# A change to a kernel

A Trainium2 kernel in raw Bass. Each change is traced through the code before it is run; then its result is given, and at the end why.

## The inputs

From the reference program:

~~~python
kernel_name = 'mk_lm_tower_d2_tok_ids256_r4_b534eb'
~~~

The reference program's inputs, by name, type and shape:

~~~text
x: int32 [16, 256]
itok_BS_0_63: int32 [16, 256]
L0_tok_move_table: float32 [250, 128]
L0_tok_pp_table: float32 [256, 32]
L0_tok_W: float32 [64, 160]
L0_tok_b: float32 [64]
L0_attn_Wk1: float32 [64, 64]
L0_attn_bk1: float32 [64]
L0_attn_Wk2: float32 [64, 64]
L0_attn_bk2: float32 [64]
L0_attn_Wq1: float32 [64, 64]
L0_attn_bq1: float32 [64]
L0_attn_Wq2: float32 [64, 64]
L0_attn_bq2: float32 [64]
L0_attn_Wv: float32 [64, 64]
L0_attn_bv: float32 [64]
L0_attn_ln_w: float32 [64]
L0_attn_ln_b: float32 [64]
L0_attn_Wo: float32 [64, 64]
L0_attn_bo: float32 [64]
L0_ffn_Wr: float32 [64, 8]
L0_ffn_br: float32 [8]
L0_ffn_ln_g: float32 [8, 64]
L0_ffn_ln_b: float32 [8, 64]
L0_ffn_W1: float32 [8, 64, 256]
L0_ffn_b1: float32 [8, 256]
L0_ffn_W2: float32 [8, 256, 64]
L0_ffn_b2: float32 [8, 64]
L1_attn_Wq: float32 [4, 64, 64]
L1_attn_Wk: float32 [4, 64, 64]
L1_attn_Wv: float32 [4, 64, 64]
L1_attn_Wo: float32 [4, 64, 64]
L1_attn_bo: float32 [4, 64]
L1_attn_ln1_g: float32 [4, 64]
L1_attn_ln1_b: float32 [4, 64]
L1_attn_W1: float32 [4, 64, 256]
L1_attn_b1: float32 [4, 256]
L1_attn_W2: float32 [4, 256, 64]
L1_attn_b2: float32 [4, 64]
L1_attn_ln2_g: float32 [4, 64]
L1_attn_ln2_b: float32 [4, 64]
L1_ffn_Wg: float32 [8, 64]
L1_ffn_bg: float32 [8]
L1_ffn_W1: float32 [8, 256, 64]
L1_ffn_b1: float32 [8, 256]
L1_ffn_W2: float32 [8, 64, 256]
L1_ffn_b2: float32 [8, 64]
~~~

## The kernel

This version passes the check below. Parts that the changes do not touch are left out, as marked.

~~~python
from contextlib import ExitStack
import concourse.bass as bass
from concourse import mybir
ALU = mybir.AluOpType
ACT = mybir.ActivationFunctionType
F32 = mybir.dt.float32
BF16 = mybir.dt.bfloat16
I32 = mybir.dt.int32
AX_X = mybir.AxisListType.X
P = 128
D = 64
S = 256
B = 16
G = 4
U = 2
GC = 512
UC = 1024
UT = 16
E = 8
HID = 256
LAYERS = 4
HEADS = 8
DH = 8
# ... lines 24 to 29 left out
class PsumPlan:
    def __init__(self):
        self.count = [0] * 8
        self.at = {}
        self.body = None
    def add(self, key, bank):
        if self.body is None:
            self.at[key] = (bank, self.count[bank], 0)
            self.count[bank] += 1
        else:
            self.body.append((key, bank))
    def loop(self):
        self.body = []
    def end(self, trips):
        per = [sum(b == bank for _, b in self.body) for bank in range(8)]
        seen = list(self.count)
        for key, bank in self.body:
            self.at[key] = (bank, seen[bank], per[bank])
            seen[bank] += 1
        self.count = [c + trips * p for c, p in zip(self.count, per)]
        self.body = None
def plan_psum():
# ... lines 52 to 57 stand in the diff
        for g in groups:
            plan.add(("xt", t, g), 6 + g % 2)
    transposes(0)
# ... lines 61 to 63 left out
        for kind in range(2):
# ... lines 65 to 73 left out
    for g in range(G):
        plan.add(("o0", g), g % 2)
    def moe(m):
# ... lines 77 to 92 stand in the diff
    for g in range(G):
        plan.add(("q", g), g % 2)
        plan.add(("k", g), 2 + g % 2)
# ... lines 96 to 104 left out
        for hc in range(2):
# ... lines 106 to 111 left out
class Chain:
    def __init__(self, eng, sem):
        self.eng, self.sem, self.n, self.i, self.per = eng, sem, 0, None, 0
# ... lines 115 to 118 left out
    def settle(self):
        self.eng.wait_ge(self.sem, self.n if self.i is None else self.n + self.i * self.per)
    def enter(self, i, per):
        self.i, self.per, self.start = i, per, self.n
    def leave(self, trips):
        assert self.n - self.start == self.per, (self.n - self.start, self.per)
        self.n = self.start + trips * self.per
        self.i = None
def lm_tower(nc, a, out):
    use = plan_psum()
    ctx = ExitStack()
    with ctx:
        def sb(name, shape, dt=F32):
            return ctx.enter_context(nc.sbuf_tensor(name, shape, dt))
        def sem(name):
            return ctx.enter_context(nc.semaphore(name))
        ctx.enter_context(nc.allow_non_contiguous_dma("small vectors and weights, once"))
        bank = [ctx.enter_context(nc.psum_tensor(f"bank{b}", [P, GC], F32)) for b in range(8)]
        Hs = sb("Hs", [P, G * GC])
        Xs = sb("Xs", [P, G * GC])
        Xn = sb("Xn", [P, G * GC])
        Cen = sb("Cen", [P, G * GC])
        Sq = sb("Sq", [P, G * GC])
        XT = sb("XT", [P, G * GC])
        stat = sb("stat", [P, U, 6, UT])
        Ph = sb("Ph", [P, G, 4 * GC])
        tok_i = Ph[:, 0:2, :].rearrange("p a b -> p (a b)").bitcast(I32)
        pp_i = Ph[:, 2:4, :].rearrange("p a b -> p (a b)").bitcast(I32)
# ... lines 147 to 159 stand in the diff
        Qf = Ph[:, 2, UC:2 * UC].rearrange("p (n c) -> p n c", n=2)
        Cm = sb("Cm", [P, 2, 2, P])
        Mm = sb("Mm", [P, 2, 2, P])
        small = sb("small", [P, G, 3, D])
# ... lines 164 to 171 stand in the diff
        iota_f = sb("iota_f", [P, 4])
        epos_i = sb("epos_i", [P, UT], I32)
        epos = sb("epos", [P, UT])
# ... lines 175 to 179 left out
        ppW = sb("ppW", [32, D])
        ppT = sb("ppT", [32, S])
        ppR = sb("ppR", [32, 10])
# ... lines 183 to 190 stand in the diff
        v_ln0 = sb("v_ln0", [P, 2])
# ... lines 192 to 202 stand in the diff
        rows1 = sb("rows1", [P, LAYERS, 2, D])
        psum_full = [sem(f"psum_full{b}") for b in range(8)]
        psum_free = [sem(f"psum_free{b}") for b in range(8)]
        tok_in = [sem(f"tok_in{g}") for g in range(G)]
        tab_in, enc_in, vec_in, l1_in = sem("tab_in"), sem("enc_in"), sem("vec_in"), sem("l1_in")
        attn_w_in, ff_w_in = sem("attn_w_in"), sem("ff_w_in")
        pack_in = [[sem(f"pack_in{m}{s}") for s in range(2)] for m in range(2)]
        out_done = sem("out_done")
        zeros_ready, consts_ready, ident_ready = sem("zeros_ready"), sem("consts_ready"), sem("ident_ready")
        pool_step, dve_step, act_step = sem("pool_step"), sem("dve_step"), sem("act_step")
        tables_ready, onehot_ready = sem("tables_ready"), sem("onehot_ready")
        tab_lhs_ready = sem("tab_lhs_ready")
# ... lines 215 to 221 stand in the diff
        qe_ready, qn_ready = sem("qe_ready"), sem("qn_ready")
        block = ctx.enter_context(nc.Block())
        def full(eng, key, i=0):
            b, n, per = use[key]
            eng.wait_ge(psum_full[b], n + 1 + i * per if per else n + 1)
        def bank_free(key, i=0):
            b, n, per = use[key]
            if n or per:
                nc.tensor.wait_ge(psum_free[b], n + i * per if per else n)
            return bank[b]
        def made(ins, key):
            ins.then_inc(psum_full[use[key][0]], 1)
        def read(ins, key):
            ins.then_inc(psum_free[use[key][0]], 1)
        def ps(key):
            return bank[use[key][0]]
        def ln_no(k, u):
            return 2 * k + u + 1
        def gsl(t, g):
            return t[:, g * GC:(g + 1) * GC]
        def usl(t, u):
            return t[:, u * UC:(u + 1) * UC].rearrange("p (t d) -> p t d", d=D)
        def tiles(t, g):
            return gsl(t, g).rearrange("p (t d) -> p t d", d=D)
        def row(ap, n=E):
            return ap.unsqueeze(1).broadcast_to([P, n, D])
        def wide(ap, n, d=D):
            return ap.unsqueeze(2).broadcast_to([P, n, d])
        @block.sync
        def _(sp):
            sp.dma_start(mtT[:, :], a["move_tableT"]).then_inc(tab_in, 16)
            sp.dma_start(tokW[:, :], a["tok_WT"][0:P, :]).then_inc(tab_in, 16)
            sp.dma_start(ppW[:, :], a["tok_WT"][P:P + 32, :]).then_inc(tab_in, 16)
            sp.dma_start(ppT[:, :], a["pp_tableT"]).then_inc(tab_in, 16)
            sp.dma_start(tokb[0:10, :], a["tok_b"].partition_broadcast(10)).then_inc(tab_in, 16)
            for g in range(G):
                sl = slice(g * UC, (g + 1) * UC)
                sp.dma_start(tok_i[:, sl], a["x"][sl].partition_broadcast(P)).then_inc(tok_in[g], 16)
                sp.dma_start(pp_i[0:10, sl], a["itok"][sl].partition_broadcast(10)).then_inc(tok_in[g], 16)
            def packs(m):
# ... lines 262 to 268 stand in the diff
                        full(sp, ("down", m, s, G - 1), i)
                        src = a[f"pack{m}"][bass.ds(2 * i + 2 + s, 1)].rearrange("e p c -> (e p) c")
# ... lines 271 to 282 stand in the diff
            with sp.Fori(0, LAYERS - 1) as i:
                full(sp, ("m", G - 1), i)
                attn_weights(a["l1_attn"][bass.ds(i + 1, 1)].rearrange("l d (w n) -> (l d) w n", w=4))
                full(sp, ("fdown", G - 1), i)
                ff_weights(a["l1_W1"][bass.ds(i + 1, 1)].rearrange("l d n -> (l d) n"),
# ... lines 288 to 294 stand in the diff
                        src = gsl(Hs, g).rearrange("p (b j k d) -> p b j k d", b=2, j=2, k=2)[:, jb, :, h, :]
                        sp.dma_start(dst, src).then_inc(out_done, 16)
            sp.wait_ge(out_done, 16 * B)
        @block.gpsimd
        def _(pool):
            step = Chain(pool, pool_step)
# ... lines 301 to 311 stand in the diff
            gp.affine_select(out=ident[:, :], in_=ident[:, :], compare_op=ALU.not_equal, fill=1.0, base=0,
                             pattern=[[-1, P]], channel_multiplier=1).then_inc(ident_ready, 1)
            hm = headmask[:, :].rearrange("p (b c) -> p b c", c=DH)
            step(gp.affine_select(out=hm, in_=hm, compare_op=ALU.is_ge, fill=0.0, base=0,
                                  pattern=[[-DH, P // DH], [0, DH]], channel_multiplier=1))
            step.settle()
            step(gp.affine_select(out=hm, in_=hm, compare_op=ALU.is_ge, fill=0.0, base=DH - 1,
                                  pattern=[[DH, P // DH], [0, DH]], channel_multiplier=-1))
            for c in (0, 2):
                tri = causal[:, c * P:(c + 1) * P]
                step(gp.affine_select(out=tri, in_=tri, compare_op=ALU.is_ge, fill=0.0, base=0,
# ... lines 323 to 335 stand in the diff
                step(gp.tensor_copy(lrow[:, :, :].rearrange("p w d -> p (w d)"),
                                    rows1[:, bass.ds(i, 1), :, :].rearrange("p l w d -> p (l w d)")))
                step.settle()
                step.leave(LAYERS)
                for w in range(2):
                    for u in range(U):
# ... lines 342 to 347 stand in the diff
            step = Chain(act, act_step)
# ... lines 349 to 356 stand in the diff
                act.dma_start(bdg[hs, 1, h * E:(h + 1) * E], a["WgT"]).then_inc(enc_in, 16)
                for n in range(2):
                    act.dma_start(v_b2[hs, n:n + 1], a["b_enc2"][n]).then_inc(vec_in, 16)
                    act.dma_start(v_ln0[hs, n:n + 1], a["ln0"][n]).then_inc(vec_in, 16)
                act.dma_start(v_b1[hs, :], a["b_enc1"][h]).then_inc(vec_in, 16)
# ... lines 362 to 369 stand in the diff
            act.dma_start(rows1[:, :, :, :].rearrange("p l w d -> p (l w d)"),
                          a["l1_rows"].partition_broadcast(P)).then_inc(l1_in, 16)
            def square(k, u, i=0):
                act.wait_ge(cen_ready, ln_no(k, u) + i)
                ac.activation(usl(Sq, u), usl(Cen, u), ACT.Square).then_inc(sq_ready, 1)
            def xt_out(t, g, i=0, scale=1.0, bias=0.0):
                full(act, ("xt", t, g), i)
                src = ps(("xt", t, g))
                if t in (0, 2, 3, 12):
                    read2 = ac.copy(gsl(XT, g), src[:, :])
                else:
                    read2 = ac.activation(gsl(XT, g), src[:, :], ACT.Identity, scale=scale, bias=bias)
                read2.then_inc(psum_free[use[("xt", t, g)][0]], 1)
# ... lines 383 to 389 left out
            act.wait_ge(vec_in, VEC_DMAS * 16)
            for g in range(G):
                for h in range(2):
# ... lines 393 to 395 left out
                    read(ac.activation(Gk[:, g % 2, h, :], ps(("enc1", g, h))[:, :], ACT.Gelu,
                                       bias=v_b1[:, 0:1]), ("enc1", g, h))
                for kind in range(2):
                    for h in range(2):
# ... lines 400 to 402 left out
                        read(ac.activation(Ph[:, g, n * GC:(n + 1) * GC], ps(key)[:, :], ACT.Tanh,
                                           bias=v_b2[:, kind:kind + 1]), key)
            for g in range(G):
                act.wait_ge(frac_ready, g + 1)
                ac.activation(Ph[:, g, :], Ph[:, g, :], ACT.Sin, scale=TWO_PI).then_inc(cs_ready, 1)
# ... lines 408 to 416 left out
            def moe(m):
# ... lines 418 to 422 left out
                for u in range(U):
                    if m == 0:
# ... lines 425 to 437 stand in the diff
                                for h in range(2):
# ... lines 439 to 446 stand in the diff
            act.wait_ge(l1_in, L1_DMAS * 16)
            scale = float(DH) ** -0.25
            with act.Fori(0, LAYERS) as i:
# ... lines 450 to 458 left out
                def kexp(g):
                    act.wait_ge(negm_ready, 4 * i + g + 1)
                    for jb in range(2):
                        c = slice(jb * S, (jb + 1) * S)
                        ins = ac.activation(Ke[:, g, c], ps(("k", g))[:, c], ACT.Exp, scale=scale,
                                            bias=ksm[:, g, 1, jb:jb + 1], accum_out=ksm[:, g, 2, jb:jb + 1])
                    read(ins, ("k", g))
                def qexp(g):
                    b, n, per = use[("q", g)]
                    act.wait_ge(psum_free[b], n + 1 + i * per)
# ... lines 469 to 522 left out
        def _(dve):
# ... lines 524 to 545 left out
            for n, (rows, add) in enumerate(((P, None), (122, None), (10, tokb))):
                full(dve, ("table", n))
                src = ps(("table", n))[0:rows, 0:D]
                if add is None:
                    ins = ve.tensor_copy(tf[0:rows, 0, :], src)
                else:
                    ins = ve.tensor_tensor(tf[0:rows, 0, :], src, add[0:rows, :], ALU.add)
                read(ins, ("table", n))
                dve.wait_ge(psum_free[2 + n], 1)
# ... lines 555 to 560 left out
                ins = ve.tensor_tensor(tabs[0:rows, n, 2, :], tf[0:rows, 1, :], tabs[0:rows, n, 1, :], ALU.subtract)
                if n < 2:
                    step(ins)
# ... lines 564 to 569 stand in the diff
                    full(dve, ("embed", g - 2))
                sl = slice(g * UC, (g + 1) * UC)
# ... lines 572 to 578 left out
            def layernorm(k, u, src, dst, i=0, eps=EPS):
# ... lines 580 to 584 left out
                ve.tensor_tensor(usl(Cen, u), usl(src, u), wide(st[:, 1, :], UT), ALU.add).then_inc(cen_ready, 1)
                dve.wait_ge(sq_ready, ln_no(k, u) + i)
# ... lines 587 to 646 left out
            def route_unit(m, u):
                lg, eq, f1, f2, t1, t2 = (route[:, n, :].rearrange("p (t e) -> p t e", e=E) for n in range(6))
                pr = prio[:, :].rearrange("p (t e) -> p t e", e=E)
                for g in (2 * u, 2 * u + 1):
                    full(dve, ("gate", m, g))
                    ins = ve.tensor_tensor(lg[:, (g % 2) * E:(g % 2 + 1) * E, :],
                                           ps(("gate", m, g))[:, 0:8 * E].rearrange("p (t e) -> p t e", e=E),
# ... lines 654 to 672 left out
                ve.tensor_tensor(rt[:, 4 + u, :], rt[:, 0, :], rt[:, 1, :], ALU.subtract).then_inc(gap_ready, 1)
                dve.wait_ge(tanh_ready, 2 * m + u + 1)
                step(ve.tensor_scalar(rt[:, 2, :], rt[:, 6 + u, :], 0.5, 0.5, ALU.mult, ALU.add))
                step(ve.tensor_scalar(rt[:, 3, :], rt[:, 6 + u, :], -0.5, 0.5, ALU.mult, ALU.add))
                step.settle()
# ... lines 678 to 725 stand in the diff
                layernorm(2, u, Hs, Xs)
# ... lines 727 to 735 stand in the diff
                step.enter(i, L1_STEPS)
                def keys_max(g):
# ... lines 738 to 741 left out
                    ve.tensor_scalar(ksm[:, g, 1, :], ksm[:, g, 0, :], -(float(DH) ** -0.25), None,
                                     ALU.mult).then_inc(negm_ready, 1)
                def queries_max(g):
# ... lines 745 to 748 left out
                    ins = ve.tensor_tensor(Qe[:, g, :].rearrange("p (n d) -> p n d", d=DH), q,
# ... lines 750 to 759 left out
                def context_out(g):
                    full(dve, ("ctx", g), i)
                    ins = ve.tensor_tensor(Cm[:, g % 2, :, :], ps(("ctx", g))[:, 0:S].rearrange(
# ... lines 763 to 815 left out
            for u in range(U):
                step(ve.tensor_tensor(usl(Hs, u), usl(Hs, u), usl(Xs, u), ALU.add))
                step.settle()
# ... lines 819 to 824 stand in the diff
        def _(pe):
            te = nc.tensor
            def col(g, j):
                return slice(g * GC + j * P, g * GC + (j + 1) * P)
            def transpose4(key, src, i=0):
                dst = bank_free(key, i)
                for j in range(4):
                    ins = te.transpose(dst[:, j * P:(j + 1) * P], src[:, j * P:(j + 1) * P], ident[:, :])
                made(ins, key)
            def xt(t, k, g, src, i=0, ki=0):
                pe.wait_ge(xn_ready, ln_no(k, g // 2) + ki)
                transpose4(("xt", t, g), gsl(src, g), i)
            def xt_in(t, g, i=0):
                b, n, per = use[("xt", t, g)]
                pe.wait_ge(psum_free[b], n + 1 + i * per if per else n + 1)
            pe.wait_ge(tab_in, 5 * 16)
            pe.wait_ge(tab_lhs_ready, 1)
            for n, (lhs, rhs, rows) in enumerate(((mtT[:, 0:P], tokW, P), (mtT[:, P:250], tokW, 122),
# ... lines 843 to 848 stand in the diff
                pe.wait_ge(onehot_ready, g + 1)
                dst = bank_free(("embed", g))
# ... lines 851 to 860 left out
            for g in range(G):
                xt(0, 0, g, Xs)
            pe.wait_ge(enc_in, 12 * 16)
# ... lines 864 to 881 stand in the diff
                    ins = te.matmul(dst[:, j * P:(j + 1) * P], XT[:, col(g, j)], bd0[:, 0, :], start=True, stop=True)
                made(ins, ("v0", g))
# ... lines 884 to 894 left out
                pe.wait_ge(psum_free[g % 2], use[("v0", g)][1] + 1)
                for h in range(2):
                    for jb in range(2):
                        key = ("score", g, h, jb)
                        b, n, _ = use[key]
                        pe.wait_ge(psum_free[b], n + 1)
# ... lines 901 to 916 left out
            def moe(m):
# ... lines 918 to 922 left out
                for g in range(G):
                    xt_in(2 if m == 0 else 12, g)
                    dst = bank_free(("gate", m, g))
                    for j in range(4):
# ... lines 927 to 964 stand in the diff
                        if n < 7:
                            up((n + 1) // 4, (n + 1) % 4, i)
                        elif not last:
                            up(0, 0, i + 1)
                        down(n // 4, n % 4, i)
                up(0, 0, 0)
# ... lines 971 to 976 stand in the diff
                def t_attn(g):
                    xt("attn", 5, g, Xn, i, 4 * i)
# ... lines 979 to 990 left out
                def sbuf_has(key):
                    b, n, per = use[key]
                    pe.wait_ge(psum_free[b], n + 1 + i * per)
# ... lines 994 to 1052 left out
                def f_up(g):
                    if g == 0:
                        pe.wait_ge(ff_w_in, 48 + 48 * i)
                    xt_in("ffn", g, i)
# ... lines 1057 to 1065 stand in the diff
                        for h in range(2):
                            sbuf_has(("fup", g, hc, h))
                    for j in range(4):
                        for h in range(2):
# ... lines 1070 to 1076 stand in the diff
                xt("ffn", 6, 1, Xn, i, 4 * i)
                f_up(0)
                f_up(1)
# ... lines 1080 to 1082 left out
                xt("ffn", 6, 3, Xn, i, 4 * i)
                f_up(2)
                f_up(3)
# ... lines 1086 to 1092 stand in the diff
    import numpy as np
    import concourse.bacc as bacc
    from concourse.bass_utils import run_bass_kernel_spmd
# ... lines 1096 to 1105 stand in the diff
    l1 = "L1_attn_"
    arrays = {
        "x": n["x"].reshape(-1), "itok": n["itok_BS_0_63"].reshape(-1),
# ... lines 1109 to 1113 left out
        "b_enc1": np.stack([n[t + "bk1"], n[t + "bq1"]])[:, :, None],
        "b_enc2": np.stack([n[t + "bk2"], n[t + "bq2"]])[:, :, None],
        "ln0": np.stack([n[t + "ln_w"], n[t + "ln_b"]])[:, :, None],
# ... lines 1117 to 1125 stand in the diff
        "l1_b1": n[l1 + "b1"].reshape(LAYERS, 2, P).transpose(2, 0, 1),
        "l1_rows": np.stack([n[l1 + "bo"], n[l1 + "b2"]], 1).reshape(-1),
    }
# ... lines 1129 to 1138 left out
~~~

## The check

Each version is built for the chip and then run in the instruction-level simulator with its race detector on. The run must end, and the outputs must be finite and agree with the reference within bounds. A version can fail by a data race, a semaphore race, a deadlock, NaN or inf, wrong values, a read of memory that it has not written, or a refusal by the build. The simulator fills memory that was never written with NaN and refuses most reads of bytes that still belong to an earlier tile.

## Change 1, to the kernel above

~~~diff
--- before.py
+++ after.py
@@ -52,6 +52,7 @@
     plan = PsumPlan()
     for n in range(3):
         plan.add(("table", n), 2 + n)
+    plan.add(("b1", 0), 5)
     for g in range(G):
         plan.add(("embed", g), g % 2)
     def transposes(t, groups=range(G)):
@@ -77,16 +78,21 @@
         transposes(2 if m == 0 else 12)
         for g in range(G):
             plan.add(("gate", m, g), 4 + g % 2)
-        if m == 0:
-            transposes(3)
+        for g in range(G):
+            for k in range(2):
+                plan.add(("xs", m, g, k), 2 * (g % 2) + k)
+            plan.add(("ct", m, g), 6 + g % 2)
         plan.loop()
         for s in range(2):
             for g in range(G):
                 for hc in range(2):
                     for h in range(2):
                         plan.add(("up", m, s, g, hc, h), 2 * hc + h)
+                plan.add(("wb", m, s, g), 6 + g % 2)
                 plan.add(("down", m, s, g), 4 + g % 2)
         plan.end(E // 2)
+        for g in range(G):
+            plan.add(("at", m, g), 6 + g % 2)
     moe(0)
     plan.loop()
     transposes("attn")
@@ -147,13 +153,16 @@
         onehot = sb("onehot", [P, 2, 3, UC], BF16)
         ppstep = sb("ppstep", [16, 2, UC])
         Gk = sb("Gk", [P, 2, 2, GC])
-        Turn = sb("Turn", [P, 4 * GC])
+        Turn = Sq
         Sc = sb("Sc", [P, 2, 4, 384])
         Vt = sb("Vt", [P, G, GC])
         Hd = sb("Hd", [P, 2, 2, 2, GC])
-        Xe = Ph[:, 3, 0:UC].rearrange("p (n c) -> p n c", n=2)
+        Xs2 = Ph[:, 0:2, :].rearrange("p a b -> p (a b)").bitcast(BF16).rearrange("p (k c) -> p k c", k=2)
+        X3 = Ph[:, 2:4, :].rearrange("p a b -> p (a b)").bitcast(BF16)[:, 0:G * E * 3 * D].rearrange(
+            "p (t n d) -> p t n d", n=3, d=D)
+        w1all = Hd[0:D, :, :, :, :].rearrange("p a b c d -> p (a b c d)")[:, 0:E * HID]
         Tmp = sb("Tmp", [P, GC])
-        Wgt = sb("Wgt", [P, GC])
+        Wb = sb("Wb", [P, 2, GC])
         Qe = Ph[:, 0, :].rearrange("p (n c) -> p n c", n=G)
         Ke = Ph[:, 1, :].rearrange("p (n c) -> p n c", n=G)
         Kt = Ph[:, 2, 0:UC].rearrange("p (n c) -> p n c", n=2)
@@ -164,8 +173,15 @@
         ksm = sb("ksm", [P, G, 4, 2])
         route = sb("route", [P, 8, UT * E])
         rt = sb("rt", [P, 8, UT])
-        comb = sb("comb", [P, G, E, E])
+        comb = sb("comb", [P, 16, 16])
+        combr = sb("combr", [P, 16, 16])
+        comb3 = sb("comb3", [P, 16, 3, 16], BF16)
+        CT = sb("CT", [P, G * GC], BF16)
         ident = sb("ident", [P, P])
+        identb = sb("identb", [P, P], BF16)
+        select = sb("select", [P, E, P], BF16)
+        selcur = sb("selcur", [P, 2, P], BF16)
+        onescol = sb("onescol", [P, 1])
         headmask = sb("headmask", [P, P])
         causal = sb("causal", [P, 384])
         iota_i = sb("iota_i", [P, 1], I32)
@@ -183,8 +199,8 @@
         tokb = sb("tokb", [16, D])
         tf = sb("tf", [P, 3, D])
         tabs = sb("tabs", [P, 3, 3, D], BF16)
-        w_enc1 = sb("w_enc1", [P, P])
-        w_enc2 = sb("w_enc2", [P, P])
+        w_enc1 = sb("w_enc1", [P, 2, P])
+        w_enc2 = sb("w_enc2", [P, 2, P])
         bd0 = sb("bd0", [P, 2, P])
         v_b1 = sb("v_b1", [P, 1])
         v_b2 = sb("v_b2", [P, 2])
@@ -192,11 +208,16 @@
         rows0 = sb("rows0", [P, 2, D])
         bdg = sb("bdg", [P, 2, 2 * E])
         rowg = sb("rowg", [P, 2, E])
-        rowb2 = sb("rowb2", [P, 2, E, D])
-        PK = 256 + 128 + 4
+        b2col = sb("b2col", [P, 2, E])
+        b1all = sb("b1all", [P, 2, E, 2])
+        b1cur = sb("b1cur", [P, 2, 2])
+        blnT = sb("blnT", [D, E])
+        PK = 256 + 128 + 1
         pack = sb("pack", [P, 2, PK])
+        wf = sb("wf", [P, 2, HID])
+        w3 = sb("w3", [P, 2, 3, HID], BF16)
         bd1 = sb("bd1", [P, 4, P])
-        ff = sb("ff", [P, 256 + 128])
+        ff = sb("ff", [P, 2 * HID + P])
         lvecs = sb("lvecs", [P, LAYERS, 6])
         lvec = sb("lvec", [P, 6])
         lrow = sb("lrow", [P, 2, D])
@@ -215,7 +236,8 @@
         cen_ready, sq_ready, xn_ready = sem("cen_ready"), sem("sq_ready"), sem("xn_ready")
         frac_ready, cs_ready, hx_ready = sem("frac_ready"), sem("cs_ready"), sem("hx_ready")
         gap_ready, tanh_ready = sem("gap_ready"), sem("tanh_ready")
-        xe_ready = sem("xe_ready")
+        w3_ready, split_ready, comb_ready = sem("w3_ready"), sem("split_ready"), sem("comb_ready")
+        at_zero, b1_in = sem("at_zero"), sem("b1_in")
         acc_done = sem("acc_done")
         bias_added = sem("bias_added")
         negm_ready = sem("negm_ready")
@@ -262,7 +284,7 @@
                 for s in range(2):
                     if m == 1:
                         full(sp, ("down", 0, s, G - 1), E // 2 - 1)
-                    w = PK if m == 0 else PK - 2
+                    w = PK if m == 0 else PK - 1
                     sp.dma_start(pack[:, s, 0:w], a[f"pack{m}"][s]).then_inc(pack_in[m][s], 16)
                 with sp.Fori(0, E // 2 - 1) as i:
                     for s in range(2):
@@ -271,12 +293,15 @@
                         sp.dma_start(pack[:, s, 0:w], src).then_inc(pack_in[m][s], 16)
             def ff_weights(src_ff, src_w2):
                 for h in range(2):
-                    sp.dma_start(ff[h * D:(h + 1) * D, 0:HID], src_ff).then_inc(ff_w_in, 16)
-                sp.dma_start(ff[:, HID:HID + P].rearrange("p (c d) -> p c d", c=2),
+                    sp.dma_start(ff[h * D:(h + 1) * D, h * HID:(h + 1) * HID], src_ff).then_inc(ff_w_in, 16)
+                sp.dma_start(ff[:, 2 * HID:2 * HID + P].rearrange("p (c d) -> p c d", c=2),
                              src_w2.rearrange("(c p) d -> p c d", c=2)).then_inc(ff_w_in, 16)
             def attn_weights(src):
                 for h in range(2):
                     sp.dma_start(bd1[h * D:(h + 1) * D, :, h * D:(h + 1) * D], src).then_inc(attn_w_in, 16)
+            sp.dma_start(w1all, a["w1all"]).then_inc(b1_in, 16)
+            sp.dma_start(blnT[:, :], a["blnT"]).then_inc(b1_in, 16)
+            sp.wait_ge(zeros_ready, 1)
             packs(0)
             attn_weights(a["l1_attn"][0].rearrange("d (w n) -> d w n", w=4))
             ff_weights(a["l1_W1"][0], a["l1_W2"][0])
@@ -288,7 +313,8 @@
                            a["l1_W2"][bass.ds(i + 1, 1)].rearrange("l d n -> (l d) n"))
             packs(1)
             for g in range(G):
-                sp.wait_ge(acc_done, 2 * E * G - G + g + 1)
+                b, n, _ = use[("at", 1, g)]
+                sp.wait_ge(psum_free[b], n + 1)
                 for h in range(2):
                     for jb in range(2):
                         dst = out[4 * g + 2 * h + jb].rearrange("(j p) d -> p j d", p=P)
@@ -301,11 +327,18 @@
             gp = nc.gpsimd
             gp.memset(bd0[:, :, :], 0.0)
             gp.memset(bdg[:, :, :], 0.0)
+            gp.memset(w_enc1[:, :, :], 0.0)
+            gp.memset(w_enc2[:, :, :], 0.0)
+            gp.memset(ff[:, :], 0.0)
+            gp.memset(comb3[:, :, :, :], 0.0)
+            gp.memset(CT[:, :], 0.0)
+            gp.memset(onescol[:, :], 1.0)
             gp.memset(bd1[:, :, :], 0.0).then_inc(zeros_ready, 1)
             step(gp.iota(iota_i[:, :], [[0, 1]], base=0, channel_multiplier=1))
             step(gp.iota(epos_i[:, :], [[0, 4], [P, 2], [0, 2]], base=1, channel_multiplier=1))
             step(gp.iota(prio_i[:, :], [[0, UT], [-1, E]], base=E, channel_multiplier=0))
             step(gp.memset(ident[:, :], 0.0))
+            step(gp.memset(select[:, :, :], 0.0))
             step(gp.memset(headmask[:, :], 1.0))
             step(gp.memset(causal[:, :], 1.0))
             step.settle()
@@ -323,13 +356,48 @@
                                       pattern=[[1, P]], channel_multiplier=-1))
             step(gp.tensor_copy(iota_f[:, 0:1], iota_i[:, :]))
             step(gp.tensor_copy(epos[:, :], epos_i[:, :]))
+            pool.wait_ge(ident_ready, 1)
+            step(gp.tensor_copy(identb[:, :], ident[:, :]))
             gp.tensor_copy(prio[:, :], prio_i[:, :]).then_inc(consts_ready, 1)
+            for part in range(3):
+                sel = select[:, :, :].rearrange("p e (h d) -> p e h d", h=2)
+                step(gp.affine_select(out=sel, in_=sel, compare_op=ALU.not_equal, fill=1.0, base=-16 * part,
+                                      pattern=[[-1, E], [-E, 2], [0, D]], channel_multiplier=1))
+                step.settle()
             pool.wait_ge(vec_in, VEC_DMAS * 16)
             for u in range(U):
                 pool.wait_ge(xn_ready, ln_no(0, u))
                 step(gp.tensor_tensor(usl(Hs, u), usl(Hs, u), usl(Xs, u), ALU.add))
                 step.settle()
                 gp.tensor_tensor(usl(Hs, u), usl(Hs, u), row(rows0[:, 1, :], UT), ALU.add).then_inc(hx_ready, 1)
+            def moe_weights(m):
+                for g in range(G):
+                    full(pool, ("gate", m, g))
+                    gp.memset(gsl(XT, g), 0.0).then_inc(at_zero, 1)
+                with pool.Fori(0, E // 2) as i:
+                    step.enter(i, 2 * 7)
+                    for s in range(2):
+                        pool.wait_ge(pack_in[m][s], 16 + 16 * i)
+                        pool.wait_ge(psum_full[3], use[("up", m, s, G - 1, 1, 1)][1] + 1 - 8 + i * 8)
+                        gcol = pack[:, s, 384:385] if m == 0 else onescol[:, :]
+                        wide_g = gcol.broadcast_to([P, HID])
+                        step(gp.tensor_tensor(wf[:, 0, :], pack[:, s, 0:HID], wide_g, ALU.mult))
+                        e = bass.ds(2 * i + s, 1)
+                        step(gp.tensor_copy(b1cur[:, s, :], b1all[:, m, e, :].rearrange("p e c -> p (e c)")))
+                        step(gp.tensor_copy(selcur[:, s, :], select[:, e, :].rearrange("p e c -> p (e c)")))
+                        step(gp.tensor_tensor(w3[:, s, 0, :], pack[:, s, 0:HID], wide_g, ALU.mult))
+                        step(gp.tensor_tensor(w3[D:P, s, 2, :], pack[D:P, s, 0:HID],
+                                              (pack[D:P, s, 384:385] if m == 0 else onescol[D:P, :]).broadcast_to(
+                                                  [D, HID]), ALU.mult))
+                        step.settle()
+                        step(gp.tensor_tensor(wf[:, 1, :], wf[:, 0, :], w3[:, s, 0, :], ALU.subtract))
+                        step(gp.tensor_tensor(w3[:, s, 1, :], wf[:, 0, :], w3[:, s, 0, :], ALU.subtract))
+                        step.settle()
+                        gp.tensor_tensor(w3[0:D, s, 2, :], wf[0:D, 1, :], w3[0:D, s, 1, :],
+                                         ALU.subtract).then_inc(w3_ready, 1)
+                        pool.wait_ge(w3_ready, E * m + 2 * i + s + 1)
+                    step.leave(E // 2)
+            moe_weights(0)
             pool.wait_ge(l1_in, L1_DMAS * 16)
             with pool.Fori(0, LAYERS) as i:
                 step.enter(i, 1)
@@ -342,6 +410,7 @@
                         pool.wait_ge(cen_ready, ln_no(5 + w, u) + 4 * i)
                         gp.tensor_tensor(usl(Xs, u), usl(Xs, u), row(lrow[:, w, :], UT), ALU.add).then_inc(bias_added, 1)
                 pool.wait_ge(bias_added, 4 * i + 4)
+            moe_weights(1)
         @block.scalar
         def _(act):
             ac = nc.scalar
@@ -349,8 +418,8 @@
             act.wait_ge(zeros_ready, 1)
             for h in range(2):
                 hs = slice(h * D, (h + 1) * D)
-                act.dma_start(w_enc1[hs, :], a["enc1"]).then_inc(enc_in, 16)
-                act.dma_start(w_enc2[hs, :], a["enc2"][h]).then_inc(enc_in, 16)
+                act.dma_start(w_enc1[hs, h, :], a["enc1"]).then_inc(enc_in, 16)
+                act.dma_start(w_enc2[hs, h, :], a["enc2"][h]).then_inc(enc_in, 16)
                 act.dma_start(bd0[hs, 0, hs], a["Wv"]).then_inc(enc_in, 16)
                 act.dma_start(bd0[hs, 1, hs], a["Wo"]).then_inc(enc_in, 16)
                 act.dma_start(bdg[hs, 0, h * E:(h + 1) * E], a["Wr"]).then_inc(enc_in, 16)
@@ -362,8 +431,9 @@
             for n in range(2):
                 act.dma_start(rows0[:, n, :], a["rows0"][n].partition_broadcast(P)).then_inc(vec_in, 16)
                 act.dma_start(rowg[:, n, :], a["rowg"][n].partition_broadcast(P)).then_inc(vec_in, 16)
-                act.dma_start(rowb2[:, n, :, :].rearrange("p e d -> p (e d)"),
-                              a["rowb2"][n].partition_broadcast(P)).then_inc(vec_in, 16)
+                for h in range(2):
+                    act.dma_start(b2col[h * D:(h + 1) * D, n, :], a["b2T"][n]).then_inc(vec_in, 16)
+            act.dma_start(b1all[:, :, :, :], a["b1all"]).then_inc(vec_in, 16)
             for h in range(2):
                 act.dma_start(lvecs[h * D:(h + 1) * D, :, 0:4], a["l1_ln"]).then_inc(l1_in, 16)
             act.dma_start(lvecs[:, :, 4:6], a["l1_b1"]).then_inc(l1_in, 16)
@@ -425,13 +495,19 @@
                         square(3, u)
                     act.wait_ge(gap_ready, 2 * m + u + 1)
                     ac.activation(rt[:, 6 + u, :], rt[:, 4 + u, :], ACT.Tanh, scale=0.5).then_inc(tanh_ready, 1)
-                    if m == 0:
-                        for g in (2 * u, 2 * u + 1):
-                            xt_out(3, g)
+                for g in range(G):
+                    for kk in range(2):
+                        key = ("xs", m, g, kk)
+                        full(act, key)
+                        dst = Xs2[:, kk, g * UC:(g + 1) * UC]
+                        read(ac.copy(dst, ps(key)[:, :].bitcast(BF16)), key)
+                    key = ("ct", m, g)
+                    full(act, key)
+                    read(ac.copy(CT[0:48, g * GC:(g + 1) * GC], ps(key)[0:48, :].bitcast(BF16)[:, 0:GC]), key)
                 func = ACT.Gelu if m == 0 else ACT.Relu
                 with act.Fori(0, E // 2) as i:
                     for s in range(2):
-                        act.wait_ge(pack_in[m][s], 16 + 16 * i)
+                        act.wait_ge(w3_ready, E * m + s + 1 + 2 * i)
                         for g in range(G):
                             n = 4 * s + g
                             for hc in range(2):
@@ -439,8 +515,13 @@
                                     key = ("up", m, s, g, hc, h)
                                     full(act, key, i)
                                     ins = ac.activation(Hd[:, n % 2, hc, h, :], ps(key)[:, :], func,
-                                                        bias=pack[:, s, 384 + hc:385 + hc])
+                                                        bias=b1cur[:, s, hc:hc + 1])
                                     read(ins, key)
+                            b, c, per = use[("down", m, s, g)]
+                            act.wait_ge(psum_free[b], c + i * per)
+                            key = ("wb", m, s, g)
+                            full(act, key, i)
+                            read(ac.copy(Wb[:, n % 2, :], ps(key)[:, :]), key)
             moe(0)
             for u in range(U):
                 square(4, u)
@@ -564,6 +645,10 @@
                     step.settle()
                 else:
                     ins.then_inc(tables_ready, 1)
+            dve.wait_ge(vec_in, VEC_DMAS * 16)
+            full(dve, ("b1", 0))
+            read(ve.tensor_tensor(b1all[:, 0, :, :].rearrange("p e c -> p (e c)"), ps(("b1", 0))[:, 0:2 * E],
+                                  b1all[:, 0, :, :].rearrange("p e c -> p (e c)"), ALU.add), ("b1", 0))
             def one_hot(g):
                 dve.wait_ge(tok_in[g], 32)
                 if g >= 2:
@@ -678,48 +763,49 @@
                 step(ve.tensor_tensor(t1, f1, wide(rt[:, 2, :], UT, E), ALU.mult))
                 step(ve.tensor_tensor(t2, f2, wide(rt[:, 3, :], UT, E), ALU.mult))
                 step.settle()
-                step(ve.tensor_tensor(comb[:, 2 * u:2 * u + 2, :, :].rearrange("p g t e -> p (g t) e"), t1, t2,
-                                      ALU.add))
-                step.settle()
-            def own_affine(n, i):
-                s, g = n % 8 // 4, n % 4
-                if g == 0:
-                    dve.wait_ge(pack_in[0][s], 16 + 16 * i)
-                dve.wait_ge(psum_full[3], use[("up", 0, 0, 0, 1, 1)][1] + n % 8 - 1 + i * 8)
-                ve.tensor_scalar(Xe[:, n % 2, :], gsl(XT, g), pack[:, s, 386:387], pack[:, s, 387:388],
-                                 ALU.mult, ALU.add).then_inc(xe_ready, 1)
-            def expert_pair(m, i, last):
-                for n in range(8):
-                    s, g = n // 4, n % 4
-                    if m == 0 and not (last and n >= 6):
-                        own_affine(n + 2, i + (n + 2) // 8)
-                    key = ("down", m, s, g)
-                    full(dve, key, i)
-                    e = bass.ds(2 * i + s, 1)
-                    b2 = rowb2[:, m, e, :].rearrange("p e d -> p (e d)")
-                    w = comb[:, g, :, e].rearrange("p t e -> p (t e)")
-                    tmp = Tmp[:, :].rearrange("p (t d) -> p t d", d=D)
-                    wgt = Wgt[:, :].rearrange("p (t d) -> p t d", d=D)
-                    read(ve.tensor_tensor(tmp, ps(key)[:, :].rearrange("p (t d) -> p t d", d=D), row(b2), ALU.add),
-                         key)
-                    dve.wait_ge(psum_free[use[key][0]], use[key][1] + 1 + i * use[key][2])
-                    step(ve.tensor_tensor(wgt, tmp, wide(w, E), ALU.mult))
-                    step.settle()
-                    ve.tensor_tensor(gsl(Hs, g), gsl(Hs, g), Wgt[:, :], ALU.add).then_inc(acc_done, 1)
-                    dve.wait_ge(acc_done, E * G * m + 8 * i + n + 1)
+                cs = slice(8 * u, 8 * u + 8)
+                step(ve.tensor_tensor(comb[:, cs, :].rearrange("p a (h e) -> p (a h) e", e=E), t1, t2, ALU.add))
+                step.settle()
+                step(ve.tensor_copy(comb3[:, cs, 0, :], comb[:, cs, :]))
+                step.settle()
+                step(ve.tensor_tensor(combr[:, cs, :], comb[:, cs, :], comb3[:, cs, 0, :], ALU.subtract))
+                step.settle()
+                step(ve.tensor_copy(comb3[:, cs, 1, :], combr[:, cs, :]))
+                step.settle()
+                ve.tensor_tensor(comb3[:, cs, 2, :], combr[:, cs, :], comb3[:, cs, 1, :],
+                                 ALU.subtract).then_inc(comb_ready, 1)
+                dve.wait_ge(comb_ready, 2 * m + u + 1)
+            def split_unit(m, u):
+                dve.wait_ge(xn_ready, ln_no(3 if m == 0 else 13, u))
+                x3 = X3[:, u * UT:(u + 1) * UT, :, :]
+                step(ve.tensor_copy(x3[:, :, 1, :], usl(Xn, u)))
+                step.settle()
+                step(ve.tensor_tensor(usl(Sq, u), usl(Xn, u), x3[:, :, 1, :], ALU.subtract))
+                step.settle()
+                step(ve.tensor_copy(x3[:, :, 0, :], usl(Sq, u)))
+                step.settle()
+                ve.tensor_tensor(x3[:, :, 2, :], usl(Sq, u), x3[:, :, 0, :], ALU.subtract).then_inc(split_ready, 1)
+                dve.wait_ge(split_ready, 2 * m + u + 1)
             def experts(m):
-                if m == 0:
-                    for g in (G - 2, G - 1):
-                        b, c, _ = use[("xt", 3, g)]
-                        dve.wait_ge(psum_free[b], c + 1)
-                    own_affine(0, 0)
-                    own_affine(1, 0)
-                trips = E // 2 - 1
-                with dve.Fori(0, trips) as i:
-                    step.enter(i, 2 * G)
-                    expert_pair(m, i, False)
-                    step.leave(trips)
-                expert_pair(m, trips, True)
+                dve.wait_ge(at_zero, G * (m + 1))
+                with dve.Fori(0, E // 2) as i:
+                    for n in range(8):
+                        s, g = n // 4, n % 4
+                        key = ("down", m, s, g)
+                        b, c, per = use[("wb", m, s, g)]
+                        dve.wait_ge(psum_free[b], c + 1 + i * per)
+                        full(dve, key, i)
+                        b2 = b2col[:, m, bass.ds(2 * i + s, 1)]
+                        read(ve.scalar_tensor_tensor(Tmp[:, :], ps(key)[:, :], b2, Wb[:, n % 2, :], ALU.add,
+                                                     ALU.mult), key)
+                        b, c, per = use[key]
+                        dve.wait_ge(psum_free[b], c + 1 + i * per)
+                        ve.tensor_tensor(gsl(XT, g), gsl(XT, g), Tmp[:, :], ALU.add).then_inc(acc_done, 1)
+                        dve.wait_ge(acc_done, E * G * m + 8 * i + n + 1)
+                for g in range(G):
+                    key = ("at", m, g)
+                    full(dve, key)
+                    read(ve.tensor_tensor(gsl(Hs, g), gsl(Hs, g), ps(key)[:, :], ALU.add), key)
             for u in range(U):
                 dve.wait_ge(psum_free[0], use[("o0", 2 * u)][1] + 1)
                 dve.wait_ge(psum_free[1], use[("o0", 2 * u + 1)][1] + 1)
@@ -727,9 +813,13 @@
             for u in range(U):
                 dve.wait_ge(xn_ready, ln_no(2, u))
                 layernorm(3, u, Xs, Xn)
+                split_unit(0, u)
                 route_unit(0, u)
             experts(0)
             for u in range(U):
+                for g in (2 * u, 2 * u + 1):
+                    b, c, _ = use[("at", 0, g)]
+                    dve.wait_ge(psum_free[b], c + 1)
                 layernorm(4, u, Hs, Xs)
             dve.wait_ge(xn_ready, ln_no(4, 1))
             with dve.Fori(0, LAYERS) as i:
@@ -819,6 +909,7 @@
             for u in range(U):
                 layernorm(13, u, Hs, Xn)
             for u in range(U):
+                split_unit(1, u)
                 route_unit(1, u)
             experts(1)
         @block.tensor
@@ -843,6 +934,14 @@
                                                   (ppR[:, :], ppW, 10))):
                 dst = bank_free(("table", n))
                 made(te.matmul(dst[0:rows, 0:D], lhs, rhs[:, :], start=True, stop=True), ("table", n))
+            pe.wait_ge(b1_in, 32)
+            dst = bank_free(("b1", 0))
+            for e in range(E):
+                for hc in range(2):
+                    c = e * HID + hc * P
+                    ins = te.matmul(dst[:, 2 * e + hc:2 * e + hc + 1], w1all[:, c:c + P], blnT[:, e:e + 1], start=True,
+                                    stop=True)
+            made(ins, ("b1", 0))
             pe.wait_ge(tables_ready, 1)
             pe.wait_ge(ident_ready, 1)
             for g in range(G):
@@ -864,18 +963,15 @@
             for g in range(G):
                 xt_in(0, g)
                 for h in range(2):
-                    hs = slice(h * D, (h + 1) * D)
                     dst = bank_free(("enc1", g, h))
-                    made(te.matmul(dst[:, :], w_enc1[hs, :], XT[hs, g * GC:(g + 1) * GC], start=True, stop=True),
-                         ("enc1", g, h))
+                    made(te.matmul(dst[:, :], w_enc1[:, h, :], gsl(XT, g), start=True, stop=True), ("enc1", g, h))
                 for kind in range(2):
-                    ks = slice(kind * D, (kind + 1) * D)
                     for h in range(2):
                         key = ("enc2", g, kind, h)
                         dst = bank_free(key)
                         b, n, _ = use[("enc1", g, h)]
                         pe.wait_ge(psum_free[b], n + 1)
-                        made(te.matmul(dst[:, :], w_enc2[ks, :], Gk[ks, g % 2, h, :], start=True, stop=True), key)
+                        made(te.matmul(dst[:, :], w_enc2[:, kind, :], Gk[:, g % 2, h, :], start=True, stop=True), key)
             for g in range(G):
                 dst = bank_free(("v0", g))
                 for j in range(4):
@@ -927,38 +1023,57 @@
                         ins = te.matmul(dst[:, j * 2 * E:(j + 1) * 2 * E], XT[:, col(g, j)], bdg[:, m, :],
                                         start=True, stop=True)
                     made(ins, ("gate", m, g))
-                if m == 0:
-                    for g in range(G):
-                        xt(3, 3, g, Xn)
+                pe.wait_ge(consts_ready, 1)
+                for g in range(G):
+                    pe.wait_ge(split_ready, 2 * m + g // 2 + 1)
+                    for k in range(2):
+                        key = ("xs", m, g, k)
+                        dst = bank_free(key)[:, :].bitcast(BF16)
+                        for h in range(2):
+                            for j in range(4):
+                                o = h * GC + j * P
+                                src = X3[:, g * 8 + 2 * j + h, k:k + 2, :].rearrange("p n d -> p (n d)")
+                                ins = te.transpose(dst[:, o:o + P], src, identb[:, :])
+                        made(ins, key)
+                    pe.wait_ge(comb_ready, 2 * m + g // 2 + 1)
+                    key = ("ct", m, g)
+                    dst = bank_free(key)[:, :].bitcast(BF16)
+                    for j in range(4):
+                        src = comb3[:, 4 * g + j, :, :].rearrange("p n c -> p (n c)")
+                        ins = te.transpose(dst[0:48, j * P:(j + 1) * P], src, identb[:, :])
+                    made(ins, key)
+                for g in range(G):
+                    for key in (("xs", m, g, 0), ("xs", m, g, 1), ("ct", m, g)):
+                        b, c, _ = use[key]
+                        pe.wait_ge(psum_free[b], c + 1)
                 def up(s, g, i):
-                    n = 4 * s + g
+                    if g == 0:
+                        pe.wait_ge(w3_ready, E * m + s + 1 + 2 * i)
+                    for hc in range(2):
+                        hcs = slice(hc * P, (hc + 1) * P)
+                        for h in range(2):
+                            key = ("up", m, s, g, hc, h)
+                            dst = bank_free(key, i)
+                            c = slice(g * UC + h * GC, g * UC + (h + 1) * GC)
+                            te.matmul(dst[:, :], w3[:, s, 0, hcs], Xs2[:, 0, c], start=True, stop=False)
+                            te.matmul(dst[:, :], w3[:, s, 1, hcs], Xs2[:, 0, c], start=False, stop=False)
+                            made(te.matmul(dst[:, :], w3[:, s, 2, hcs], Xs2[:, 1, c], start=False, stop=True), key)
+                    key = ("wb", m, s, g)
+                    dst = bank_free(key, i)
+                    made(te.matmul(dst[:, :], selcur[:, s, :], CT[:, g * GC:(g + 1) * GC], start=True, stop=True), key)
+                def down(s, g, i):
                     if g == 0:
                         pe.wait_ge(pack_in[m][s], 16 + 16 * i)
-                    if m == 0:
-                        pe.wait_ge(xe_ready, 8 * i + n + 1)
-                        src = Xe[:, n % 2, :]
-                    else:
-                        src = gsl(XT, g)
-                    for hc in range(2):
-                        dst = [bank_free(("up", m, s, g, hc, h), i) for h in range(2)]
-                        for h in range(2):
-                            hs = slice(h * D, (h + 1) * D)
-                            made(te.matmul(dst[h][:, :], pack[hs, s, hc * P:(hc + 1) * P], src[hs, :], start=True,
-                                           stop=True), ("up", m, s, g, hc, h))
-                def down(s, g, i):
                     key = ("down", m, s, g)
                     dst = bank_free(key, i)
                     for hc in range(2):
                         for h in range(2):
                             b, n, per = use[("up", m, s, g, hc, h)]
                             pe.wait_ge(psum_free[b], n + 1 + i * per)
-                    for j in range(4):
+                    for hc in range(2):
                         for h in range(2):
-                            o = (2 * j + h) * D
-                            for hc in range(2):
-                                ins = te.matmul(dst[:, o:o + D], Hd[:, (4 * s + g) % 2, hc, h, j * P:(j + 1) * P],
-                                                pack[:, s, HID + hc * D:HID + (hc + 1) * D], start=(hc == 0),
-                                                stop=(hc == 1))
+                            ins = te.matmul(dst[h * D:(h + 1) * D, :], pack[:, s, HID + hc * D:HID + (hc + 1) * D],
+                                            Hd[:, (4 * s + g) % 2, hc, h, :], start=(hc == 0), stop=(hc == 1))
                     made(ins, key)
                 def pair(i, last):
                     for n in range(8):
@@ -971,6 +1086,9 @@
                 with pe.Fori(0, E // 2 - 1) as i:
                     pair(i, False)
                 pair(E // 2 - 1, True)
+                for g in range(G):
+                    pe.wait_ge(acc_done, E * G * m + 28 + g + 1)
+                    transpose4(("at", m, g), gsl(XT, g))
             moe(0)
             pe.wait_ge(attn_w_in, 32)
             with pe.Fori(0, LAYERS) as i:
@@ -1057,9 +1175,9 @@
                     for hc in range(2):
                         dst = [bank_free(("fup", g, hc, h), i) for h in range(2)]
                         for h in range(2):
-                            hs = slice(h * D, (h + 1) * D)
-                            made(te.matmul(dst[h][:, :], ff[hs, hc * P:(hc + 1) * P],
-                                           XT[hs, g * GC:(g + 1) * GC], start=True, stop=True), ("fup", g, hc, h))
+                            c = h * HID + hc * P
+                            made(te.matmul(dst[h][:, :], ff[:, c:c + P], gsl(XT, g), start=True, stop=True),
+                                 ("fup", g, hc, h))
                 def f_down(g):
                     dst = bank_free(("fdown", g), i)
                     for hc in range(2):
@@ -1070,7 +1188,7 @@
                             o = (2 * j + h) * D
                             for hc in range(2):
                                 ins = te.matmul(dst[:, o:o + D], Hd[:, g % 2, hc, h, j * P:(j + 1) * P],
-                                                ff[:, HID + hc * D:HID + (hc + 1) * D], start=(hc == 0),
+                                                ff[:, 2 * HID + hc * D:2 * HID + (hc + 1) * D], start=(hc == 0),
                                                 stop=(hc == 1))
                     made(ins, ("fdown", g))
                 xt("ffn", 6, 0, Xn, i, 4 * i)
@@ -1086,7 +1204,7 @@
                 f_down(2)
                 f_down(3)
             moe(1)
-VEC_DMAS = 10 + 6
+VEC_DMAS = 10 + 4 + 4 + 1
 L1_DMAS = 4
 L1_STEPS = 80
 def kernel(**inputs):
@@ -1096,10 +1214,9 @@
     n = {k: np.asarray(v) for k, v in inputs.items()}
     def cat(*xs, axis=-1):
         return np.concatenate(xs, axis=axis)
-    def pack(w1, w2, b1, *more):
+    def pack(w1, w2, *more):
         e = w1.shape[0]
-        cols = [cat(w1, w1, axis=1), w2.reshape(e, 2, P, D).transpose(0, 2, 1, 3).reshape(e, P, 2 * D),
-                b1.reshape(e, 2, P).transpose(0, 2, 1)]
+        cols = [cat(w1, w1, axis=1), w2.reshape(e, 2, P, D).transpose(0, 2, 1, 3).reshape(e, P, 2 * D)]
         cols += [cat(v, v)[:, :, None] for v in more]
         return cat(*cols)
     t = "L0_attn_"
@@ -1117,9 +1234,12 @@
         "rows0": np.stack([n[t + "bv"], n[t + "bo"]]),
         "Wr": n["L0_ffn_Wr"], "WgT": n["L1_ffn_Wg"].T,
         "rowg": np.stack([n["L0_ffn_br"], n["L1_ffn_bg"]]),
-        "rowb2": np.stack([n["L0_ffn_b2"].reshape(-1), n["L1_ffn_b2"].reshape(-1)]),
-        "pack0": pack(n["L0_ffn_W1"], n["L0_ffn_W2"], n["L0_ffn_b1"], n["L0_ffn_ln_g"], n["L0_ffn_ln_b"]),
-        "pack1": pack(n["L1_ffn_W1"].transpose(0, 2, 1), n["L1_ffn_W2"].transpose(0, 2, 1), n["L1_ffn_b1"]),
+        "b2T": np.stack([n["L0_ffn_b2"].T, n["L1_ffn_b2"].T]),
+        "b1all": np.stack([n["L0_ffn_b1"], n["L1_ffn_b1"]]).reshape(2, E, 2, P).transpose(3, 0, 1, 2),
+        "blnT": n["L0_ffn_ln_b"].T,
+        "w1all": n["L0_ffn_W1"].transpose(1, 0, 2).reshape(D, E * HID),
+        "pack0": pack(n["L0_ffn_W1"], n["L0_ffn_W2"], n["L0_ffn_ln_g"]),
+        "pack1": pack(n["L1_ffn_W1"].transpose(0, 2, 1), n["L1_ffn_W2"].transpose(0, 2, 1)),
         "l1_attn": cat(n[l1 + "Wq"], n[l1 + "Wk"], n[l1 + "Wv"], n[l1 + "Wo"]),
         "l1_W1": n[l1 + "W1"], "l1_W2": n[l1 + "W2"],
         "l1_ln": np.stack([n[l1 + v] for v in ("ln1_g", "ln1_b", "ln2_g", "ln2_b")], -1).transpose(1, 0, 2),
~~~

### Trace

1. Hunks in order.
- plan: ("b1",0) in bank 5; "xs" in banks 0-3, "ct", "wb", "at" in banks 6/7; transposes(3) removed.
- SBUF: Turn aliases Sq; Xs2 and X3 are BF16 views of Ph; w1all is a view of Hd; new Wb, combr, comb3, CT, identb, select, selcur, onescol, b2col, b1all, b1cur, blnT, wf, w3; w_enc1, w_enc2, ff widened; rowb2, Wgt removed; PK = 385.
- Semaphores: w3_ready, split_ready, comb_ready, at_zero, b1_in replace xe_ready.
- SP: w1all and blnT loads, wait on zeros_ready, output waits on ("at",1,g).
- Pool: new memsets, identb, select, moe_weights.
- ACT: block-diagonal encoder weights, b2col, b1all; evacuation of xs, ct, wb.
- DVE: b1 add, comb split, split_unit, new experts.
- PE: b1 matmuls, full-K enc and fup matmuls, BF16 transposes, new up, down, at.
- Host: VEC_DMAS = 19, new arrays.

2. Do the zero-fills precede the DMAs? The new memsets sit before `gp.memset(bd1...).then_inc(zeros_ready, 1)`, on the same partitions. Per the Trainium skill, GPSIMD Engine Reference, core k serves partitions 16k..16k+15 of every instruction and begins the next only after finishing its share. ACT has `act.wait_ge(zeros_ready, 1)`, and SP gains `sp.wait_ge(zeros_ready, 1)` ahead of ff_weights. Both writers are held.

3. Does VEC_DMAS match? First ACT loop: per h, 2 v_b2 + 2 v_ln0 + 1 v_b1 = 5, so 10. Then rows0 and rowg give 4, b2col 4, b1all 1. The total is 19, equal to 10 + 4 + 4 + 1. enc_in keeps its DMA count.

4. SBUF growth per partition: Turn −8192, Wb against Wgt +2048, comb group +2560, CT +4096, identb +256, select +2048, selcur +512, w_enc +1024, rowb2 −4096, wf +2048, w3 +3072, ff +1024, small vectors about +230. Net about +6.5 KiB. Some allocations are left out, so the total cannot be formed.

5. Is ("b1",0) a correct use of bank 5? Sixteen matmuls with `start=True, stop=True` each write one column 0..15. Per the Trainium skill, PSUM — Partial Sum Buffer, first_mm clears bits and leaves data, so earlier columns survive. PE waits `b1_in` ≥ 32, both DMAs. DVE waits `vec_in` and `full(dve, ("b1", 0))` and reads `[:, 0:2 * E]`. Hd is overwritten only by ACT after w3_ready, which follows the gate matmuls, later on PE than these.

6. Pool loop counters for m = 0. Seven step() calls per s, so 14 per trip, matching `step.enter(i, 2 * 7)`. Bank 3 carries 4 "up" uses per s and 8 per trip. With n0 the count of bank 3 before the loop, key s=0, g=3 has n0+3, so the wait is n0−4+8i. At i=1 that is n0+4: all four s=0 uses of trip 0 are made. For s=1, i=1 the value is n0+8, the last s=1 use of trip 0. w3 is therefore protected. At i=0 the values are n0−4 and n0; the second is met by the ("xs",0,3,1) transposes, which need no w3, so no cycle forms.

7. Who reads selcur and b1cur last? In `up`, the order is ("up",s,3,1,1) with `made` to psum_full[3], then the "wb" matmul, `te.matmul(dst[:, :], selcur[:, s, :], CT[...])`, in bank 7. ACT reads `bias=b1cur[:, s, hc:hc + 1]` after `full(act, key, i)` on that same psum_full[3] increment. Both reads come after the event in step 6's wait, so that wait does not cover the rewrite in trip i=1 by `gp.tensor_copy(b1cur[:, s, :], ...)` and `gp.tensor_copy(selcur[:, s, :], ...)`.

8. Does another pool wait cover them? `pool.wait_ge(pack_in[m][s], 16 + 16 * i)` at i=1 needs SP's refill, issued after `full(sp, ("down", m, s, G - 1), 0)`. down(s,3,0) waits `psum_free[b] ≥ n + 1` for all four up keys of g=3, which ACT raises on the activations that read b1cur. Earlier g are covered the same way by their own down. The down matmuls also complete after the wb matmul, since the Trainium skill, TensorE: Matmul & The Clock Gate, states that matmuls finish in program order. The pack_in wait closes step 7, including i=3 and the entry to m=1 through `full(sp, ("down", 0, s, G - 1), E // 2 - 1)`. The same chain covers pool's pack reads through w3_ready.

9. Wb and Tmp. For n=2, ACT waits `psum_free[4] ≥ c`, the DVE read of down n=0, which also read `Wb[:, 0, :]`. DVE waits `psum_free` of "wb" ≥ c+1+i·per before reading it. Tmp is guarded by the psum_free wait and by `acc_done`. The final "at" wait 32m+28+g+1 gives 29..32 for m=0, trip 3, n=4..7. Deadlock check: up(n+1) needs ACT's frees of n; ACT's wb(n) needs DVE's down(n−2), which PE issued earlier. The chain advances.

10. XT zeroing. Pool memsets gsl(XT,g) after `full(pool, ("gate", m, g))`; DVE waits `at_zero ≥ 4(m+1)`, exactly all increments. ACT's next XT write follows the xt("attn") transposes, later on PE than "at".

11. BF16 transposes. Each dst slice starts at 2·o bytes with o a multiple of 128, even length, so words are aligned. A bank holds 1024 BF16 values: h·512 + j·128 + 128 tops out at 1024. The ct output covers partitions 0..47, ACT copies `[0:48]`, and CT rows 48..127 were zeroed. identb is written by a step just before the prio copy that raises `consts_ready`, on the same partitions, and PE waits on consts_ready. Neither the copy's own pool_step increment nor select has a direct PE wait, but select reaches PE only via selcur after `step.settle()`.

12. Values. k=0 gives [x_mid; x_hi], k=1 gives [x_hi; x_lo]. w3[0] = w_hi twice, w3[1] = w_mid twice, w3[2] = [w_lo; w_hi]. The sum is hi·mid + hi·hi + mid·mid + mid·hi + lo·hi + hi·lo, near fp32 accuracy. select fills 1.0 where p = 16·part + 8h + e, matching comb3's (n c) row n·16 + h·8 + e. X3 tile g·8+2j+h matches XT rows h·64+d, column j·128+p. The bias W1ᵀ·ln_b + b1 and the row scale ln_g reproduce the old affine. down groups h=0 and h=1 lie in different quadrants. The values agree.

13. Aliases. Turn = Sq: Turn's users are left out. X3 over Ph[2:4] is written after layernorm 3, which follows the o0 waits; for m=1 the last Qf readers lie in omitted lines. In split_unit, Sq's previous readers precede xn_ready. For m=0, u=1, ACT's `square(3, 1)` follows cen_ready(3,1) and writes only usl(Sq,1). For layernorm 4 the new "at" waits guard Hs.

14. Operand legality. Pool ops use matching partition ranges and no PSUM. `scalar_tensor_tensor` has one PSUM input, and a register-indexed b2col scalar at partition 0.

15. Weighing. No printed line gives a certain fault. The riskiest new access is the pool rewrite of selcur and b1cur, closed by `pool.wait_ge(pack_in[m][s], 16 + 16 * i)` through the down semaphore. Residual risks are the aliases in omitted lines, identb's indirect ordering, and SBUF space. The forecast is that the version passes.

Verdict before the run: it passes the check (chance of passing: 57 in 100).

### Result

The version failed with a data race.

~~~text
RaceCondition: Serialization hazard (Pool instruction with Q7 core 4 reading SBUF partitions 64-79 then Pool instruction with Q7 core 0 reading SBUF partitions 64-79): the earlier instruction is Pool instruction #45 and engine Pool is only synchronized with Pool instructions through #37 when the current instruction issues; two Q7 cores both reading, or both writing, the same 16 SBUF partitions at the same time can corrupt data and hang the Pool engine (seen on trn2 hardware). Make the Pool engine wait for the earlier instruction's completion before it issues the current one.
Earlier instruction:
I-283 :  PL TensorTensor out=[dt.bfloat16@w3_set:[[1536, 128], [1, 256]]] in=[dt.float32@pack_set:[[770, 128], [1, 256]], dt.float32@pack_set+384:[[770, 128], [0, 256]]] op=AluOpType.mult  update:S[pool_step]++1
Current instruction:
I-284 :  PL TensorTensor out=[dt.bfloat16@w3_set+98816:[[1536, 64], [1, 256]]] in=[dt.float32@pack_set+49280:[[770, 64], [1, 256]], dt.float32@pack_set+49664:[[770, 64], [0, 256]]] op=AluOpType.mult  update:S[pool_step]++1
~~~

## Trying a fix

The message pairs two reads of pack in moe_weights(0), s = 0. I-283 writes w3[:, s, 0, :] over 128 partitions; I-284 writes w3[D:P, s, 2, :], since 98816 = 64 * 1536 + 512, and reads pack from partition 64, since 49280 = 64 * 770. Pool counts its Q7 cores from the operand's start partition, so core 4 reads partitions 64-79 in I-283 and core 0 reads them in I-284. The change added both with no wait between; step.settle() stands only after I-284. Pool is synchronized through #37, while I-283 is #45. One repair is to make Pool wait for I-283 before issuing I-284. A settle between them supplies that and also covers the preceding full-width steps. The final w3[0:D, s, 2, :] step starts at partition 0 and already follows a settle.

~~~diff
--- before.py
+++ after.py
@@ -387,4 +387,5 @@
                         step(gp.tensor_copy(selcur[:, s, :], select[:, e, :].rearrange("p e c -> p (e c)")))
                         step(gp.tensor_tensor(w3[:, s, 0, :], pack[:, s, 0:HID], wide_g, ALU.mult))
+                        step.settle()
                         step(gp.tensor_tensor(w3[D:P, s, 2, :], pack[D:P, s, 0:HID],
                                               (pack[D:P, s, 384:385] if m == 0 else onescol[D:P, :]).broadcast_to(
~~~

The added settle waits for the four preceding steps of this s, including I-283, before the upper-half product issues. The settle after that product separates it from the next full-width operations. A settle adds no pool_step increment, so step.enter(i, 2 * 7) still matches, and no storage is added. The wait names only Pool's own earlier steps, so it cannot close a cycle. The main risk is another race, especially around Ph or Turn in omitted lines, or wrong values that this early fault hid. Chance of passing: 67 in 100.

The patched version passed the check.

The run confirms that one added settle clears the reported pair and that the check finds no later fault; the patched version was not run on a chip. It cures the fault with a real wait on Pool's own earlier steps, in both calls of `moe_weights`. It gives up the overlap between the full-width steps and the upper-half product, and no part of the change. The printed lines show no other place to mend.

## Why change 1 failed

The deciding rule comes from the message: two Q7 cores must not both read, or both write, the same 16 partitions at one time. The Trainium skill, GPSIMD Engine Reference, agrees that consecutive Pool instructions are no barrier between cores. Before the change Pool had no `moe_weights`, so these reads did not exist. The message reports corruption and hangs on trn2 hardware; no chip run is shown.

The trace in hindsight. Step 14 dismissed the place: "Pool ops use matching partition ranges and no PSUM." That compared the operands inside each instruction. Steps 2 and 11 compared the ranges of neighbouring Pool instructions for the memsets and `identb`, but no step did so inside `moe_weights`. Step 6 counted the seven `step()` calls without noting that five are issued before the first `step.settle()` there, the fifth on `pack[D:P, ...]`. The trace never asked whether the map used in step 2 also holds for an operand starting at partition 64, nor whether two reads could conflict. Step 2's statement of that map for every instruction is false: it holds only for a start of 0.

Step 15's "No printed line gives a certain fault" was false: the `D:P` slice beside a full-range read of `pack`, with no wait, showed it. Step 6's counts for bank 3 hold for m = 0 as traced. The patch leaves the places that step 15 named as residual risks (aliases, `identb`, space) as they were, and the check of the patched version raised none of them.

To carry over. When a change leaves two GpSimd compute instructions, next to each other or not, that both read, or both write, the same SBUF partitions but start at different partitions, check that a wait that covers the earlier one's completion, or an explicit drain, stands between them, even when both only read.
